# A change to a kernel

A Trainium2 kernel in raw Bass. Each change is traced through the code before it is run; then its result is given, and at the end why.

## The inputs

From the reference program:

~~~python
kernel_name = 'mk_recurrent_d2_jaxref_r8_415e50'
~~~

The reference program's inputs, by name, type and shape:

~~~text
L0_attn_x: float32 [8, 512, 128]
L0_attn_Wg: float32 [128, 128]
L0_attn_bg: float32 [128]
L0_attn_Wv: float32 [128, 128]
L0_attn_bv: float32 [128]
L0_attn_Wd: float32 [128, 128]
L0_attn_bd: float32 [128]
L0_ffn_macro_w: float32 [128, 4]
L0_ffn_micro_w: float32 [4, 128, 2]
L0_ffn_gate_w: float32 [8, 128, 256]
L0_ffn_up_w: float32 [8, 128, 256]
L0_ffn_down_w: float32 [8, 256, 128]
L1_attn_Wq: float32 [128, 128]
L1_attn_bq: float32 [128]
L1_attn_Wk: float32 [128, 128]
L1_attn_bk: float32 [128]
L1_attn_Wv: float32 [128, 128]
L1_attn_bv: float32 [128]
L1_attn_Wo: float32 [128, 128]
L1_attn_bo: float32 [128]
L1_ffn_gate_w: float32 [8, 128]
L1_ffn_w1: float32 [8, 128, 128]
L1_ffn_w2: float32 [8, 128, 128]
L1_ffn_w3: float32 [8, 128, 128]
L1_ffn_w1s: float32 [1, 128, 128]
L1_ffn_w2s: float32 [1, 128, 128]
L1_ffn_w3s: float32 [1, 128, 128]
~~~

## The kernel

This version passes the check below. Parts that the changes do not touch are left out, as marked.

~~~python
from contextlib import ExitStack
import concourse.bass as bass
from concourse import mybir
ALU = mybir.AluOpType
ACT = mybir.ActivationFunctionType
AX_X = mybir.AxisListType.X
F32 = mybir.dt.float32
I32 = mybir.dt.int32
U32 = mybir.dt.uint32
P = 128
SEQS = 8
TPS = 4
SEQ = TPS * P
TILES = SEQS * TPS
HALVES = 2
HT = TILES // HALVES
HSEQ = SEQS // HALVES
GROUPS = 4
EPG = 2
F0 = 256
FT = HT + GROUPS - 1
SORTED = HALVES * FT
ROW = P + EPG
HC = EPG * F0 // P
E1 = 8
PAIRS = E1 // 2
UNITS = PAIRS + 1
USEQ = UNITS * TPS
GU0 = EPG * F0
W0 = 2 * GU0 + HC * P
NR = GROUPS + GROUPS * EPG
RING = 3
BANKS = (0, 1, 7)
SCORE_BANKS = (6, 4, 5, 6)
LN_EPS = 1e-5
TOPK_EPS = 1e-9
ATT_EPS = 1e-6
MAGIC = float(1 << 23)
C_ID, C_LOWER, C_CAUSAL, C_ONES = (i * P for i in range(4))
C_FALL = C_CAUSAL + SEQ
C_TILE = C_FALL + E1
CONSTS = C_TILE + FT
# ... lines 43 to 45 left out
):
    ctx = ExitStack()
    with ctx:
        def sb(name, shape, dt=F32):
            return ctx.enter_context(nc.sbuf_tensor(name, shape, dt))
        def sem(name):
            return ctx.enter_context(nc.semaphore(name))
        sorted_rows = nc.dram_tensor("sorted_rows", [SORTED * P, ROW], F32, kind="Internal").ap()
        sorted_y = nc.dram_tensor("sorted_y", [SORTED * P, P], F32, kind="Internal").ap()
# ... lines 55 to 58 left out
        ps = ctx.enter_context(nc.psum_tensor("ps", [P, 8, 512], F32))
        cst = sb("cst", [P, CONSTS])
        ident = cst[:, C_ID:C_ID + P]
# ... lines 62 to 148 left out
        den = sb("den", [P, TPS])
        s1 = sb("s1", [P, TPS, P])
        sg1 = sb("sg1", [P, RING, 2 * P])
        h1 = sb("h1", [P, RING, 2 * P])
        h1T = sb("h1T", [P, 2, 2 * P])
        gf = sb("gf", [P, 2, P])
        of = sb("of", [P, 2, P])
        xo = sb("xo", [P, 2, P])
        names = """dummy_set warm x_in consts_in attn0_in attn1_in experts0_in experts1_in zeroed zero_tile pool_const
            chain vars rstds normed turned xnT_ready routed lgT_ready lg_turned scored rows_ready
            counted placed slots_ready group_ready bias0_ready bias1_ready
            rec_mm rec_act rec_x rec_scan rec_turned rec_out fused fused_out
            f_row f_turned f_w f_xT f_gate f_up f_sg f_h f_hT f_hTs f_down f_y gathered
            c_chain c_gy c_var c_rstd c_xn c_turned c_xT c_copy c_q c_k c_lin c_expq c_qkT
            c_v c_lg c_lgm c_exp c_scores c_a c_at c_num c_den c_s1
            m_gu m_sg m_h m_hT m_hTs m_y m_gf m_of m_xo""".split()
        s = {n: sem(n) for n in names}
        sorted_in = [sem(f"sorted_in{h}") for h in range(HALVES)]
        y_stored = [sem(f"y_stored{h}") for h in range(HALVES)]
        o_stored = [sem(f"o_stored{i}") for i in range(2)]
        def wait(eng, name, value):
            if not (isinstance(value, int) and value <= 0):
                eng.wait_ge(s[name] if isinstance(name, str) else name, value)
        FREE = 16
        scattered = [sem(f"scattered{h}") for h in range(HALVES)]
        def tile_of(tiles, n):
            return tiles[bass.ds(n, 1)].rearrange("o p c -> (o p) c")
        def seq_of(tiles, q):
            return tiles[:, bass.ds(q * TPS, TPS), :]
        def tile_at(tiles, n):
            return tiles[:, bass.ds(n, 1), :].rearrange("p o c -> p (o c)")
        block = ctx.enter_context(nc.Block())
        @block.sync
        def _(sp):
            for q in range(HSEQ):
                sp.dma_start(xa[:, TPS * q:TPS * (q + 1), :], x_t[q]).then_inc(s["x_in"], 16)
            sp.dma_start(cst[:, :], consts).then_inc(s["consts_in"], 16)
            sp.dma_start(r0[:, :], router0).then_inc(s["consts_in"], 16)
            sp.wait_ge(s["x_in"], 16 * HSEQ)
            for q in range(HSEQ, SEQS):
                sp.dma_start(xa[:, TPS * q:TPS * (q + 1), :], x_t[q]).then_inc(s["x_in"], 16)
            sp.dma_start(a0w[:, :], attn0_w).then_inc(s["attn0_in"], 16)
            sp.dma_start(a0b[:, :], attn0_b).then_inc(s["attn0_in"], 16)
            sp.wait_ge(s["zero_tile"], 1)
            sp.dma_start(sorted_rows.rearrange("(p n r) c -> p n (r c)", p=P, r=2),
                         zero_rows[:, :].unsqueeze(1).broadcast_to([P, SORTED // 2, 2 * ROW])).then_inc(s["zeroed"], 16)
            for to, src in ((a1w, attn1_w), (a1b, attn1_b), (wo, wo1), (bo, bo1)):
                sp.dma_start(to[:, :], src).then_inc(s["attn1_in"], 16)
            sp.dma_start(w0s[:, :], experts0).then_inc(s["experts0_in"], 16)
            sp.dma_start(vg_w[:, P:P + E1], w13[:, (2 * E1 + 2) * P:]).then_inc(s["experts1_in"], 16)
            sp.dma_start(w13s[:, :], w13[:, 0:(2 * E1 + 2) * P]).then_inc(s["experts1_in"], 16)
            sp.dma_start(w2s[:, :], w2).then_inc(s["experts1_in"], 16)
            for h in range(HALVES):
                sp.wait_ge(scattered[h], 16 * HT)
                n = slice(FT * h, FT * (h + 1))
                sp.dma_start(sorted_sb[:, n, :], rows_t[:, n, :]).then_inc(sorted_in[h], 16)
            for h in range(HALVES):
                sp.wait_ge(s["f_y"], FT * (h + 1))
                n = slice(FT * h, FT * (h + 1))
                sp.dma_start(y_t[:, n, :], sorted_sb[:, n, 0:P]).then_inc(y_stored[h], 16)
            with sp.Fori(0, SEQS) as b:
                for t in range(TPS):
                    sp.wait_ge(s["m_xo"], b * TPS + t + 1)
                    sp.dma_start(tile_of(out_t, b * TPS + t), xo[:, t % 2, :]).then_inc(o_stored[t % 2], 16)
            for par in range(2):
                sp.wait_ge(o_stored[par], FREE + 16 * TILES // 2)
            for h in range(HALVES):
                sp.wait_ge(y_stored[h], 16)
        @block.gpsimd
        def _(pool):
            pool.memset(minus_half[:, :], -0.5).then_inc(s["pool_const"], 1)
            pool.memset(zero_rows[:, :], 0.0).then_inc(s["zero_tile"], 1)
            pool.memset(vo[:, :, P:P + 1], 1.0).then_inc(s["pool_const"], 1)
            pool.memset(minus_one[:, :], -1.0).then_inc(s["pool_const"], 1)
            pool.wait_ge(s["pool_const"], 3)
            for i in range(2 * HALVES):
                pool.wait_ge(s["vars"], i + 1)
                if i >= 2:
                    pool.wait_ge(s["normed"], 2 * (i - 1))
                part = slice((i % 2) * 2 * TPS, (i % 2 + 1) * 2 * TPS)
                pool.tensor_tensor(rstd[:, part], var[:, part], minus_half[:, :], ALU.pow).then_inc(s["rstds"], 1)
            pool.wait_ge(s["zeroed"], 16)
            for h in range(HALVES):
                pool.wait_ge(s["slots_ready"], h + 1)
                pool.wait_ge(s["rows_ready"], HSEQ * (h + 1))
                for t in range(HT * h, HT * (h + 1)):
                    pool.indirect_dma_start(
                        sorted_rows, bass.IndirectOffsetOnAxis(ap=slot[:, t:t + 1], axis=0),
                        rows[:, t, :], None).then_inc(scattered[h], 16)
            def gather(b):
                if b % HSEQ == 0:
                    pool.wait_ge(y_stored[b // HSEQ], 16)
                if b > 0:
                    pool.wait_ge(s["gathered"], 16 * TPS * b)
                for t in range(TPS * b, TPS * (b + 1)):
                    pool.indirect_dma_start(
                        ya[:, t, :], None, sorted_y[0:FT * P * (b // HSEQ + 1)],
                        bass.IndirectOffsetOnAxis(ap=slot[:, t:t + 1], axis=0)).then_inc(s["gathered"], 16)
            def row_at_hand(n, par):
                wait(pool, "f_turned", n - 1)
                wait(pool, "f_w", n - 1)
                pool.tensor_copy(srow[:, par, :], tile_at(sorted_sb, n)).then_inc(s["f_row"], 1)
            def rows_at_hand(i):
                for par in range(2):
                    row_at_hand(2 * i + par, par)
            mid = FT // 2
            pool.wait_ge(sorted_in[0], 16)
            rows_at_hand(0)
            with pool.Fori(1, mid) as i:
                rows_at_hand(i)
            pool.wait_ge(sorted_in[1], 16)
            late = SORTED // 2 - HSEQ
            with pool.Fori(mid, late) as i:
                rows_at_hand(i)
            for b in range(HSEQ):
                rows_at_hand(late + b)
                gather(b)
            gather(HSEQ)
            for b in range(SEQS):
                pool.wait_ge(s["c_var"], b + 1)
                pool.tensor_tensor(rstd1[:, :], var1[:, :], minus_half[:, 0:TPS], ALU.pow).then_inc(s["c_rstd"], 1)
                if HSEQ + 1 + b < SEQS:
                    gather(HSEQ + 1 + b)
                pool.wait_ge(s["c_xT"], b + 1)
                for t in range(TPS):
                    if b > 0:
                        pool.wait_ge(s["m_gu"], USEQ * (b - 1) + UNITS * (t + 1))
                    pool.tensor_copy(xc[:, t, :], xn1T[:, t * P:(t + 1) * P]).then_inc(s["c_copy"], 1)
        @block.scalar
        def _(act):
            act.wait_ge(s["dummy_set"], 1)
            nc.scalar.activation(dummy[:, 1:2], dummy[:, 0:1], ACT.Silu).then_inc(s["warm"], 1)
            def xnT_out(h, j):
                act.wait_ge(s["turned"], HSEQ * h + j + 1)
                q = HSEQ * h + j
                nc.scalar.copy(xnT[:, q * SEQ:(q + 1) * SEQ], ps[:, j, :]).then_inc(s["xnT_ready"], 1)
            def lgT_out(h, j):
                act.wait_ge(s["routed"], HSEQ * h + j + 1)
                if HSEQ * h + j >= 2:
                    act.wait_ge(s["lg_turned"], HSEQ * h + j - 1)
                nc.scalar.copy(lgT[:, j % 2, :], ps[0:NR, 4 + j % 2, :]).then_inc(s["lgT_ready"], 1)
            for h in range(HALVES):
# ... lines 291 to 297 left out
                lgT_out(h, 3)
                act.wait_ge(s["lg_turned"], HSEQ * (h + 1))
                nc.scalar.activation(th_r[:, :, :], ps[:, 6, 0:HT * NR].rearrange("p (t r) -> p t r", r=NR),
                                     ACT.Tanh, scale=0.5).then_inc(s["scored"], 1)
                for j in range(HSEQ):
                    t = HT * h + TPS * j
                    nc.scalar.copy(rows[:, t:t + TPS, 0:P], xnb[:, TPS * j:TPS * (j + 1), :]).then_inc(s["rows_ready"], 1)
            act.wait_ge(s["bias0_ready"], 1)
            def rec_tanh(q, par):
                act.wait_ge(s["rec_mm"], q + 1)
                wait(act, "rec_scan", q - 1)
                nc.scalar.activation(tg[:, par, :], ps[:, 3 * par, :], ACT.Tanh, bias=a0bh[:, 0:1], scale=0.5)
                nc.scalar.activation(tv[:, par, :], ps[:, 3 * par + 1, :], ACT.Tanh, bias=a0b[:, 1:2])
                nc.scalar.activation(td[:, par, :], ps[:, 3 * par + 2, :], ACT.Tanh, bias=a0bh[:, 2:3],
                                     scale=0.5).then_inc(s["rec_act"], 1)
            def rec_out(q, par):
                act.wait_ge(s["rec_turned"], q + 1)
                nc.scalar.copy(seq_of(sT, q), ps[:, 6 + par, :].rearrange("p (t d) -> p t d", d=P)).then_inc(s["rec_out"], 1)
            def rec_pair(i):
                rec_tanh(2 * i, 0)
                if not (isinstance(i, int) and i == 0):
                    rec_out(2 * i - 1, 1)
                rec_tanh(2 * i + 1, 1)
                rec_out(2 * i, 0)
# ... lines 322 to 325 left out
            def sxT_out(n, par):
                act.wait_ge(s["f_turned"], n + 1)
                nc.scalar.copy(sxT[:, par, :], ps[:, 7, 0:P]).then_inc(s["f_xT"], 1)
            def gate_silu(n, par):
                act.wait_ge(s["f_gate"], n + 1)
                wait(act, "f_h", n - 1)
                nc.scalar.activation(sg0[:, par, :], ps[:, par, :], ACT.Silu).then_inc(s["f_sg"], 1)
            def h0T_out(n, par):
                act.wait_ge(s["f_hT"], n + 1)
                nc.scalar.copy(h0T[:, par, :], ps[:, 4 + par, :]).then_inc(s["f_hTs"], 1)
            def experts0_slot(n, par, before=1, after=1):
                gate_silu(n, par)
                if after:
                    sxT_out(n + 1, 1 - par)
                if before:
                    h0T_out(n - 1, 1 - par)
            sxT_out(0, 0)
            experts0_slot(0, 0, before=0)
            experts0_slot(1, 1)
            with act.Fori(1, SORTED // 2 - 1) as i:
                experts0_slot(2 * i, 0)
                experts0_slot(2 * i + 1, 1)
# ... lines 348 to 350 left out
            def front(k, u):
                if u == 0:
                    act.wait_ge(s["gathered"], 16 * TPS * (k + 1))
                    nc.scalar.activation(gy[:, :].rearrange("p (t d) -> p t d", d=P), seq_of(ya, k),
                                         ACT.Silu).then_inc(s["c_gy"], 1)
                if u == 10:
                    act.wait_ge(s["c_turned"], k + 1)
                    wait(act, "c_copy", TPS * k)
                    nc.scalar.copy(xn1T[:, :], ps[:, 4, :]).then_inc(s["c_xT"], 1)
                for at_u, i, name in ((13, 0, "c_q"), (14, 1, "c_k")):
                    if u == at_u:
                        act.wait_ge(s[name], k + 1)
                        nc.scalar.activation(linq[:, i, :], ps[:, 5 + i, :], ACT.Identity,
                                             bias=a1b1[:, i:i + 1]).then_inc(s["c_lin"], 1)
                if u == 16:
                    act.wait_ge(s["c_lin"], 2 * (k + 1))
                    for i in range(2):
                        nc.scalar.activation(expq[:, i, :], linq[:, i, :], ACT.Exp,
                                             bias=minus_one[:, 0:1]).then_inc(s["c_expq"], 1)
                    act.wait_ge(s["c_lgm"], k + 1)
                    nc.scalar.activation(e1[:, :, :], lg[:, :, :], ACT.Exp).then_inc(s["c_exp"], 1)
            def unit_silu(j, u):
                t, p = divmod(u, UNITS)
                n = USEQ * j + u
                if u == 0:
                    act.wait_ge(s["c_scores"], j + 1)
                act.wait_ge(s["m_gu"], n + 1)
                if u >= RING:
                    act.wait_ge(s["m_h"], n - 2)
                bank = ps[:, BANKS[u % RING], :]
                if p < PAIRS:
                    for e in range(2):
                        last = nc.scalar.activation(sg1[:, u % RING, e * P:(e + 1) * P], bank[:, e * P:(e + 1) * P],
                                                    ACT.Silu, scale=score[:, t, 2 * p + e:2 * p + e + 1])
                else:
                    last = nc.scalar.activation(sg1[:, u % RING, 0:P], bank[:, 0:P], ACT.Silu)
                last.then_inc(s["m_sg"], 1)
            def unit_hT(j, u):
                n = USEQ * j + u
                w = 2 * P if u % UNITS < PAIRS else P
                act.wait_ge(s["m_hT"], n + 1)
                nc.scalar.copy(h1T[:, u % 2, 0:w], ps[:, 2, 0:w]).then_inc(s["m_hTs"], 1)
            def final_silu(j, t):
                act.wait_ge(s["m_y"], USEQ * j + UNITS * (t + 1))
                nc.scalar.activation(gf[:, t % 2, :], ps[:, 3, 0:P], ACT.Silu).then_inc(s["m_gf"], 1)
            def step(k, fronts=True, tiles=True):
                for u in range(USEQ):
                    if tiles:
                        unit_silu(k - 1, u)
                        if u >= 2:
                            unit_hT(k - 1, u - 2)
                        if u >= UNITS + 2 and (u - 2) % UNITS == 0:
                            final_silu(k - 1, (u - 2) // UNITS - 1)
                    if fronts:
                        front(k, u)
                if tiles:
                    unit_hT(k - 1, USEQ - 2)
                    unit_hT(k - 1, USEQ - 1)
                    final_silu(k - 1, TPS - 1)
            act.wait_ge(s["bias1_ready"], 1)
            act.wait_ge(s["pool_const"], 3)
            step(0, tiles=False)
            with act.Fori(1, SEQS) as k:
                step(k)
            step(SEQS, fronts=False)
        @block.tensor
        def _(pe):
            pe.wait_ge(s["consts_in"], 32)
            def turn_xn(h, j):
                pe.wait_ge(s["normed"], HSEQ * h + j + 1)
                for t in range(TPS):
                    last = pe.transpose(ps[:, j, t * P:(t + 1) * P], xnb[:, TPS * j + t, :], ident)
                last.then_inc(s["turned"], 1)
            def route(h, j):
                q = HSEQ * h + j
                pe.wait_ge(s["xnT_ready"], q + 1)
                if q >= 2:
                    pe.wait_ge(s["lgT_ready"], q - 1)
                pe.matmul(ps[0:NR, 4 + j % 2, :], r0[:, :], xnT[:, q * SEQ:(q + 1) * SEQ],
                          start=True, stop=True).then_inc(s["routed"], 1)
            def turn_logits(h, j):
                pe.wait_ge(s["lgT_ready"], HSEQ * h + j + 1)
                if h > 0 and j == 0:
                    pe.wait_ge(s["scored"], h)
                for t in range(TPS):
                    c = (TPS * j + t) * NR
                    last = pe.transpose(ps[:, 6, c:c + NR], lgT[:, j % 2, t * P:(t + 1) * P], ident[0:NR, 0:NR])
                last.then_inc(s["lg_turned"], 1)
            for h in range(HALVES):
# ... lines 440 to 451 left out
                pe.wait_ge(s["counted"], h + 1)
                pe.matmul(ps[:, 7, 0:GROUPS], lower, cum[:, :, HT - 1], start=True, stop=True)
                pe.matmul(ps[:, 7, GROUPS:2 * GROUPS], ones, cum[:, :, HT - 1], start=True, stop=True).then_inc(s["placed"], 1)
            pe.wait_ge(s["attn0_in"], 32)
            def rec_project(q, par):
                wait(pe, "rec_act", q - 1)
                for i in range(3):
                    last = pe.matmul(ps[:, 3 * par + i, :], a0w[:, i * P:(i + 1) * P],
                                     xnT[:, bass.ds(q * SEQ, SEQ)], start=True, stop=True)
                last.then_inc(s["rec_mm"], 1)
            def rec_turn(q, par):
                pe.wait_ge(s["rec_scan"], q + 1)
                for t in range(TPS):
                    last = pe.transpose(ps[:, 6 + par, t * P:(t + 1) * P], scan[:, par, t * P:(t + 1) * P], ident)
                last.then_inc(s["rec_turned"], 1)
            def rec_pair(i):
                rec_project(2 * i, 0)
                if not (isinstance(i, int) and i == 0):
                    rec_turn(2 * i - 1, 1)
                rec_project(2 * i + 1, 1)
                rec_turn(2 * i, 0)
# ... lines 473 to 475 left out
            rec_turn(SEQS - 1, 1)
            pe.wait_ge(s["rec_out"], SEQS)
            pe.wait_ge(s["attn1_in"], 16 * 4)
            pe.wait_ge(s["bias1_ready"], 1)
            pe.matmul(ps[:, 6, 0:P], a1w[:, 2 * P:3 * P], wo[:, :], start=True, stop=True)
            pe.matmul(ps[:, 6, P:2 * P], bv_cols[:, :], wo[:, :], start=True, stop=True).then_inc(s["fused"], 1)
            pe.wait_ge(s["experts0_in"], 16)
            pe.wait_ge(s["group_ready"], HALVES)
            at_hand = [pe.alloc_register(f"at_hand{par}") for par in range(2)]
            behind = [pe.alloc_register(f"behind{par}") for par in range(2)]
            def group_of(reg):
                return pe.snap(reg, min_val=0, max_val=(GROUPS - 1) * W0)
            def turn_rows(n, par):
                pe.wait_ge(s["f_row"], n + 1)
                pe.transpose(ps[:, 7, 0:P], srow[:, par, 0:P], ident).then_inc(s["f_turned"], 1)
            def gate(n, par):
                g = group_of(at_hand[par])
                pe.wait_ge(s["f_xT"], n + 1)
                pe.matmul(ps[:, par, :], sxT[:, par, :], w0s[:, bass.ds(g, GU0)],
                          start=True, stop=True).then_inc(s["f_gate"], 1)
            def up(n, par):
                g = group_of(at_hand[par])
                pe.matmul(ps[:, 2 + par, :], sxT[:, par, :], w0s[:, bass.ds(g + GU0, GU0)],
                          start=True, stop=True).then_inc(s["f_up"], 1)
            def turn_h0(n, par):
                pe.wait_ge(s["f_h"], n + 1)
                for c in range(HC):
                    last = pe.transpose(ps[:, 4 + par, c * P:(c + 1) * P], h0[:, par, c * P:(c + 1) * P], ident)
                last.then_inc(s["f_hT"], 1)
            def down(n, par):
                g = group_of(behind[par])
                pe.wait_ge(s["f_hTs"], n + 1)
                wait(pe, "f_y", n)
                for c in range(HC):
                    last = pe.matmul(ps[:, 6, 0:P], h0T[:, par, c * P:(c + 1) * P],
                                     w0s[:, bass.ds(g + 2 * GU0 + c * P, P)], start=(c == 0), stop=(c == HC - 1))
                last.then_inc(s["f_down"], 1)
            def experts0_slot(n, par, before=2, after=1):
                gate(n, par)
                if before > 1:
                    down(n - 2, par)
                pe.reg_mov(behind[par], at_hand[par])
                if after:
                    turn_rows(n + 1, 1 - par)
                up(n, par)
                if after:
                    pe.reg_load(at_hand[1 - par], group[0:1, bass.ds(n + 1, 1)])
                if before > 0:
                    turn_h0(n - 1, 1 - par)
            pe.reg_load(at_hand[0], group[0:1, 0:1])
            turn_rows(0, 0)
            pe.wait_ge(s["fused_out"], 1)
            experts0_slot(0, 0, before=0)
            experts0_slot(1, 1, before=1)
            with pe.Fori(1, SORTED // 2 - 1) as i:
                experts0_slot(2 * i, 0)
                experts0_slot(2 * i + 1, 1)
# ... lines 533 to 539 left out
            def front(k, u):
                if u == 9:
                    pe.wait_ge(s["c_xn"], k + 1)
                    for t in range(TPS):
                        last = pe.transpose(ps[:, 4, t * P:(t + 1) * P], xn1[:, t, :], ident)
                    last.then_inc(s["c_turned"], 1)
                if u == 11:
                    pe.wait_ge(s["c_xT"], k + 1)
                    wait(pe, "c_s1", k)
                    pe.matmul(ps[:, 5, :], a1w[:, 0:P], xn1T[:, :], start=True, stop=True).then_inc(s["c_q"], 1)
                if u == 12:
                    pe.matmul(ps[:, 6, :], a1w[:, P:2 * P], xn1T[:, :], start=True, stop=True).then_inc(s["c_k"], 1)
                for at_u, bank, pair in ((12, 4, 0), (14, 5, 1)):
                    if u == at_u:
                        if pair:
                            pe.wait_ge(s["c_lin"], 2 * k + 1)
                        for t in (2 * pair, 2 * pair + 1):
                            o = (t % 2) * (P + E1)
                            last = pe.matmul(ps[:, bank, o:o + P + E1], xn1T[:, t * P:(t + 1) * P], vg_w[:, :],
                                             start=True, stop=True)
                        last.then_inc(s["c_v"], 1)
            def scores(k, sr):
                if sr == 0:
                    pe.wait_ge(s["c_qkT"], 2 * (k + 1))
                    pe.wait_ge(s["c_lg"], 2 * (k + 1))
                if sr == 3:
                    pe.wait_ge(s["c_at"], TPS * k + 1)
                pe.matmul(ps[:, SCORE_BANKS[sr], 0:SEQ - sr * P], kT[:, sr * P:(sr + 1) * P], qT[:, sr * P:SEQ],
                          start=True, stop=True).then_inc(s["c_a"], 1)
            def attend(j):
                pe.wait_ge(s["c_at"], TPS * (j + 1))
                for c in range(TPS):
                    o = (c % 2) * (P + 1)
                    for sr in range(c + 1):
                        last = pe.matmul(ps[:, 5 + c // 2, o:o + P + 1], at[:, sr, c * P:(c + 1) * P], vo[:, sr, :],
                                         start=(sr == 0), stop=(sr == c))
                last.then_inc(s["c_num"], 1)
            def unit_gu(j, u):
                t, p = divmod(u, UNITS)
                w = 4 * P if p < PAIRS else 2 * P
                if p == 0:
                    pe.wait_ge(s["c_copy"], TPS * j + t + 1)
                if u >= RING:
                    pe.wait_ge(s["m_h"], USEQ * j + u - RING + 1)
                pe.matmul(ps[:, BANKS[u % RING], 0:w], xc[:, t, :], w13s[:, 4 * P * p:4 * P * p + w],
                          start=True, stop=True).then_inc(s["m_gu"], 1)
            def unit_turn(j, u):
                n = USEQ * j + u
                pe.wait_ge(s["m_h"], n + 1)
                if u > 0:
                    pe.wait_ge(s["m_hTs"], n)
                for e in range(2 if u % UNITS < PAIRS else 1):
                    last = pe.transpose(ps[:, 2, e * P:(e + 1) * P], h1[:, u % RING, e * P:(e + 1) * P], ident)
                last.then_inc(s["m_hT"], 1)
            def unit_down(j, u):
                t, p = divmod(u, UNITS)
                n = USEQ * j + u
                pe.wait_ge(s["m_hTs"], n + 1)
                if p == 0:
                    pe.wait_ge(s["m_gf"], FREE + TPS * j + t)
                for e in range(2 if p < PAIRS else 1):
                    last = pe.matmul(ps[:, 3, 0:P], h1T[:, u % 2, e * P:(e + 1) * P],
                                     w2s[:, (2 * p + e) * P:(2 * p + e + 1) * P],
                                     start=(p == 0 and e == 0), stop=(p == PAIRS))
                last.then_inc(s["m_y"], 1)
            def step(k, fronts=True, tiles=True):
                for u in range(USEQ):
                    if tiles:
                        unit_gu(k - 1, u)
                        if u == 1:
                            attend(k - 1)
                        if u >= 2:
                            unit_turn(k - 1, u - 2)
                        if u >= 3:
                            unit_down(k - 1, u - 3)
                    if fronts:
                        front(k, u)
                if fronts:
                    scores(k, 0)
                    scores(k, 1)
                if tiles:
                    unit_turn(k - 1, USEQ - 2)
                    unit_down(k - 1, USEQ - 3)
                if fronts:
                    scores(k, 2)
                    scores(k, 3)
                if tiles:
                    unit_turn(k - 1, USEQ - 1)
                    unit_down(k - 1, USEQ - 2)
                    unit_down(k - 1, USEQ - 1)
            step(0, tiles=False)
            with pe.Fori(1, SEQS) as k:
                step(k)
            step(SEQS, fronts=False)
        @block.vector
        def _(dve):
            chain = [0]
            def link(ins):
                chain[0] += 1
                ins.then_inc(s["chain"], 1)
                dve.wait_ge(s["chain"], chain[0])
            nc.vector.memset(dummy[:, :], 0.0).then_inc(s["dummy_set"], 1)
            dve.sem_inc(s["m_gf"], FREE)
            for par in range(2):
                dve.sem_inc(o_stored[par], FREE)
            def stats(h):
                dve.wait_ge(s["x_in"], 16 * HSEQ * (h + 1))
                for i in range(2):
                    r = range(2 * TPS * i, 2 * TPS * (i + 1))
                    for t in r:
                        last = nc.vector.bn_stats(st[:, t, :], xa[:, HT * h + t, :])
                    link(last)
                    for t in r:
                        last = nc.vector.bn_aggr(mv[:, t, :], st[:, t, :])
                    link(last)
                    nc.vector.tensor_scalar(var[:, r.start:r.stop], mv[:, r.start:r.stop, 1], LN_EPS, None,
                                            ALU.add).then_inc(s["vars"], 1)
            def normalise(h):
                if h > 0:
                    dve.wait_ge(s["turned"], HSEQ * h)
                    dve.wait_ge(s["rows_ready"], HSEQ * h)
                for j in range(HSEQ):
                    if j % 2 == 0:
                        dve.wait_ge(s["rstds"], 2 * h + j // 2 + 1)
                    for t in range(TPS * j, TPS * (j + 1)):
                        last = nc.vector.tensor_scalar(xnb[:, t, :], xa[:, HT * h + t, :], mv[:, t, 0:1], rstd[:, t:t + 1],
                                                       ALU.subtract, ALU.mult)
                    last.then_inc(s["normed"], 1)
            def slots(h):
                dve.wait_ge(s["scored"], h + 1)
                link(nc.vector.tensor_scalar(sc_r[:, :, :], th_r[:, :, :], 0.5, 0.5, ALU.mult, ALU.add))
                macro = sc_r[:, :, 0:GROUPS]
                micro = sc_r[:, :, GROUPS:NR].rearrange("p t (g e) -> p t g e", e=EPG)
                to_groups = [P, HT, GROUPS]
                link(nc.vector.tensor_reduce(best[:, :], macro, AX_X, ALU.max))
                link(nc.vector.tensor_tensor(ohg[:, :, :], macro, best[:, :].unsqueeze(2).broadcast_to(to_groups), ALU.is_ge))
                link(nc.vector.tensor_tensor(ohg[:, :, :], ohg[:, :, :],
# ... lines 677 to 724 left out
            dve.wait_ge(s["attn0_in"], 32)
            nc.vector.tensor_scalar(a0bh[:, :], a0b[:, :], 0.5, None, ALU.mult).then_inc(s["bias0_ready"], 1)
            dve.wait_ge(s["attn1_in"], 16 * 4)
            nc.vector.tensor_scalar(a1b1[:, :], a1b[:, 0:2], 1.0, None, ALU.add)
            nc.vector.tensor_scalar(bv_cols[:, :], ones, a1b[:, 2:3], None, ALU.mult).then_inc(s["bias1_ready"], 1)
            slots(1)
            def rec_scan(q, par):
                dve.wait_ge(s["rec_act"], q + 1)
                nc.vector.tensor_scalar(td[:, par, :], td[:, par, :], 0.499, 0.5, ALU.mult, ALU.add).then_inc(s["rec_x"], 1)
                nc.vector.scalar_tensor_tensor(tg[:, par, :], tg[:, par, :], 1.0, tv[:, par, :],
                                               ALU.add, ALU.mult).then_inc(s["rec_x"], 1)
                dve.wait_ge(s["rec_x"], 2 * q + 2)
                wait(dve, "rec_turned", q - 1)
                nc.vector.tensor_tensor_scan(scan[:, par, :], td[:, par, :], tg[:, par, :], 0.0,
                                             ALU.mult, ALU.add).then_inc(s["rec_scan"], 1)
            def rec_pair(i):
                rec_scan(2 * i, 0)
                rec_scan(2 * i + 1, 1)
# ... lines 743 to 748 left out
            def weights(n, par):
                dve.wait_ge(s["f_row"], n + 1)
                wait(dve, "f_h", n - 1)
                nc.vector.tensor_copy(sw[:, par, :], srow[:, par, P:ROW]).then_inc(s["f_w"], 1)
            def hidden(n, par):
                dve.wait_ge(s["f_sg"], n + 1)
                wait(dve, "f_hT", n - 1)
                dve.wait_ge(s["f_w"], n + 1)
                dve.wait_ge(s["f_up"], n + 1)
                for e in range(EPG):
                    c = slice(e * F0, (e + 1) * F0)
                    last = nc.vector.scalar_tensor_tensor(h0[:, par, c], sg0[:, par, c], sw[:, par, e:e + 1],
                                                          ps[:, 2 + par, c], ALU.mult, ALU.mult)
                last.then_inc(s["f_h"], 1)
            def result(n):
                dve.wait_ge(s["f_down"], n + 1)
                nc.vector.tensor_copy(tile_at(sorted_sb, n)[:, 0:P], ps[:, 6, 0:P]).then_inc(s["f_y"], 1)
            def experts0_slot(n, par, before=2, after=1):
                if after:
                    weights(n + 1, 1 - par)
                if before > 1:
                    result(n - 2)
                hidden(n, par)
# ... lines 772 to 781 left out
            R_AT = (1, 1, 0, 0, 1, 1, 0, 0, 0, 0, 0, 0, 0, 0, 0, 1, 0, 4, 4, 8)
            R_STEPS = sum(R_AT)
            def front(k, u):
                n = [R_STEPS * k + sum(R_AT[:u])]
                def then(ins):
                    n[0] = n[0] + 1
                    ins.then_inc(s["c_chain"], 1)
                    dve.wait_ge(s["c_chain"], n[0])
# ... lines 790 to 811 left out
                for at_u, bank, pair in ((13, 4, 0), (15, 5, 1)):
                    if u == at_u:
                        dve.wait_ge(s["c_v"], 2 * k + pair + 1)
                        two = ps[:, bank, 0:2 * (P + E1)].rearrange("p (t c) -> p t c", c=P + E1)
                        nc.vector.tensor_tensor(vo[:, 2 * pair:2 * pair + 2, 0:P], two[:, :, 0:P],
                                                bv_wo[:, :].unsqueeze(1).broadcast_to([P, 2, P]), ALU.add)
                        nc.vector.tensor_copy(lg[:, 2 * pair:2 * pair + 2, :], two[:, :, P:P + E1]).then_inc(s["c_lg"], 1)
                if u == 15:
                    dve.wait_ge(s["c_lg"], 2 * (k + 1))
                    then(nc.vector.tensor_reduce(rm[:, :], lg[:, :, :], AX_X, ALU.max))
                    nc.vector.tensor_tensor(lg[:, :, :], lg[:, :, :], rm[:, :].unsqueeze(2).broadcast_to(by_expert),
                                            ALU.subtract).then_inc(s["c_lgm"], 1)
                for i, at_u in enumerate((16, 17)):
                    if u == at_u:
                        dve.wait_ge(s["c_expq"], 2 * k + i + 1)
                        nc.vector.scalar_tensor_tensor((qT, kT)[i][:, :], expq[:, i, :], 1.0, linq[:, i, :],
                                                       ALU.min, ALU.max).then_inc(s["c_qkT"], 1)
                if u == 17:
                    dve.wait_ge(s["c_exp"], k + 1)
# ... lines 831 to 834 left out
                for at_u, src, oh in ((18, pr, oh1), (19, rq, oh2)):
                    if u == at_u:
                        if oh is oh2:
                            then(nc.vector.scalar_tensor_tensor(rq[:, :, :], oh1[:, :, :], -2.0, pr[:, :, :], ALU.mult, ALU.add))
                            then(nc.vector.tensor_reduce(rm[:, :], rq[:, :, :], AX_X, ALU.max))
                        then(nc.vector.tensor_tensor(oh[:, :, :], src[:, :, :], rm[:, :].unsqueeze(2).broadcast_to(by_expert), ALU.is_ge))
                        then(nc.vector.tensor_tensor(oh[:, :, :], oh[:, :, :], fall.unsqueeze(1).broadcast_to(by_expert), ALU.mult))
                        then(nc.vector.tensor_reduce(rs[:, :], oh[:, :, :], AX_X, ALU.max))
                        then(nc.vector.tensor_tensor(oh[:, :, :], oh[:, :, :], rs[:, :].unsqueeze(2).broadcast_to(by_expert), ALU.is_equal))
                if u == 19:
                    then(nc.vector.tensor_tensor(oh1[:, :, :], oh1[:, :, :], oh2[:, :, :], ALU.add))
                    then(nc.vector.tensor_tensor(pr[:, :, :], pr[:, :, :], oh1[:, :, :], ALU.mult))
                assert not isinstance(k, int) or n[0] == R_STEPS * k + sum(R_AT[:u + 1]), (u, n)
            def scores_out(k):
                nc.vector.tensor_copy(score[:, :, :], pr[:, :, :]).then_inc(s["c_scores"], 1)
            def masked(k, sr):
                dve.wait_ge(s["c_a"], TPS * k + sr + 1)
                w = SEQ - sr * P
                nc.vector.tensor_tensor(at[:, sr, sr * P:SEQ], ps[:, SCORE_BANKS[sr], 0:w], cst[:, C_CAUSAL:C_CAUSAL + w],
                                        ALU.mult).then_inc(s["c_at"], 1)
            def attention(j):
                dve.wait_ge(s["c_num"], j + 1)
                for i in range(2):
                    nc.vector.tensor_scalar(den[:, 2 * i:2 * i + 2],
                                            ps[:, 5 + i, 0:2 * (P + 1)].rearrange("p (t c) -> p t c", c=P + 1)[:, :, P],
                                            ATT_EPS, None, ALU.add).then_inc(s["c_den"], 1)
                dve.wait_ge(s["c_den"], 3 * j + 2)
                nc.vector.reciprocal(den[:, :], den[:, :]).then_inc(s["c_den"], 1)
                dve.wait_ge(s["c_den"], 3 * j + 3)
                for c in range(TPS):
                    o = (c % 2) * (P + 1)
                    last = nc.vector.scalar_tensor_tensor(s1[:, c, :], ps[:, 5 + c // 2, o:o + P], den[:, c:c + 1], bo[:, :],
                                                          ALU.mult, ALU.add)
                last.then_inc(s["c_s1"], 1)
            def unit(j, u):
                t, p = divmod(u, UNITS)
                n = USEQ * j + u
                w = 2 * P if p < PAIRS else P
                bank = ps[:, BANKS[u % RING], :]
                dve.wait_ge(s["m_sg"], n + 1)
                if u >= RING:
                    dve.wait_ge(s["m_hT"], n - 2)
                for e in range(w // P):
                    c = slice(e * P, (e + 1) * P)
                    last = nc.vector.scalar_tensor_tensor(
                        h1[:, u % RING, c], sg1[:, u % RING, c], score[:, t, 2 * p + e:2 * p + e + 1] if p < PAIRS else 1.0,
                        bank[:, w + e * P:w + (e + 1) * P], ALU.mult, ALU.mult)
                last.then_inc(s["m_h"], 1)
            def final(j, t):
                par = t % 2
                m = TPS * j + t
                dve.wait_ge(s["m_gf"], FREE + m + 1)
                nc.vector.tensor_tensor(of[:, par, :], gf[:, par, :], s1[:, t, :], ALU.mult).then_inc(s["m_of"], 1)
                dve.wait_ge(s["m_of"], m + 1)
                dve.wait_ge(o_stored[par], FREE + 16 * (2 * j + t // 2))
                nc.vector.tensor_tensor(xo[:, par, :], of[:, par, :], tile_at(xa, m), ALU.add).then_inc(s["m_xo"], 1)
            def step(k, fronts=True, tiles=True):
                for u in range(USEQ):
                    if tiles:
                        unit(k - 1, u)
                        if u == 3:
                            attention(k - 1)
                        if u >= UNITS + 2 and (u - 2) % UNITS == 0:
                            final(k - 1, (u - 2) // UNITS - 1)
                    if fronts:
                        front(k, u)
                if fronts:
                    scores_out(k)
                    for sr in range(TPS):
                        masked(k, sr)
                if tiles:
                    final(k - 1, TPS - 1)
            step(0, tiles=False)
            with dve.Fori(1, SEQS) as k:
                step(k)
            step(SEQS, fronts=False)
def kernel(**inputs):
    import numpy as np
    import concourse.bacc as bacc
    from concourse import mybir as mb
    from concourse.bass_utils import run_bass_kernel_spmd
    f = {k: np.asarray(v) for k, v in inputs.items()}
    cat = np.concatenate
    consts = np.zeros((P, CONSTS), np.float32)
    consts[:, C_ID:C_ID + P] = np.eye(P)
    consts[:, C_LOWER:C_LOWER + P] = np.triu(np.ones((P, P)), 1)
    consts[:, C_CAUSAL:C_CAUSAL + P] = np.triu(np.ones((P, P)))
    consts[:, C_ONES:C_FALL] = 1.0
    consts[:, C_FALL:C_FALL + E1] = np.arange(E1, 0, -1)
    consts[:, C_TILE:C_TILE + FT] = np.arange(FT)
    def columns(*names):
        return np.stack([f[n] for n in names], axis=1)
    ge = lambda w: w.reshape(GROUPS, EPG, P, F0).transpose(2, 0, 1, 3).reshape(P, GROUPS, EPG * F0)
    down = f["L0_ffn_down_w"].reshape(GROUPS, HC, P, P).transpose(2, 0, 1, 3).reshape(P, GROUPS, -1)
    experts0 = cat([ge(f["L0_ffn_gate_w"]), ge(f["L0_ffn_up_w"]), down], axis=2).reshape(P, -1)
    micro = f["L0_ffn_micro_w"].transpose(1, 0, 2).reshape(P, -1)
    pairs = lambda w: w.reshape(PAIRS, 2, P, P).transpose(2, 0, 1, 3).reshape(P, PAIRS, 2 * P)
    w13 = cat([cat([pairs(f["L1_ffn_w1"]), pairs(f["L1_ffn_w3"])], axis=2).reshape(P, -1),
               f["L1_ffn_w1s"][0], f["L1_ffn_w3s"][0], f["L1_ffn_gate_w"].T], axis=1)
    w2 = cat([f["L1_ffn_w2"].transpose(1, 0, 2).reshape(P, -1), f["L1_ffn_w2s"][0]], axis=1)
    arrays = {
        "x": f["L0_attn_x"],
        "consts": consts,
        "router0": cat([f["L0_ffn_macro_w"], micro], axis=1),
        "attn0_w": cat([f["L0_attn_Wg"].T, f["L0_attn_Wv"].T, f["L0_attn_Wd"].T], axis=1),
        "attn0_b": columns("L0_attn_bg", "L0_attn_bv", "L0_attn_bd"),
        "experts0": experts0,
        "attn1_w": cat([f["L1_attn_Wq"].T, f["L1_attn_Wk"].T, f["L1_attn_Wv"]], axis=1),
        "attn1_b": columns("L1_attn_bq", "L1_attn_bk", "L1_attn_bv"),
        "wo1": f["L1_attn_Wo"].T,
        "bo1": np.tile(f["L1_attn_bo"], (P, 1)),
        "w13": w13,
        "w2": w2,
    }
    nc = bacc.Bacc("TRN2", target_bir_lowering=False, num_devices=1)
    named, args = {}, []
    for name, a in arrays.items():
        a = np.ascontiguousarray(a)
        named[f"in_{name}"] = a
        args.append(nc.dram_tensor(f"in_{name}", a.shape, mb.dt.from_np(a.dtype), kind="ExternalInput").ap())
    args.append(nc.dram_tensor("out_x", arrays["x"].shape, mb.dt.from_np(arrays["x"].dtype), kind="ExternalOutput").ap())
    gated_recurrent_moe_two_layers(nc, *args)
    r = run_bass_kernel_spmd(nc, [named], core_ids=[0])
    return r.results[0]["out_x"]
~~~

## The check

Each version is built for the chip and then run in the instruction-level simulator with its race detector on. The run must end, and the outputs must be finite and agree with the reference within bounds. A version can fail by a data race, a semaphore race, a deadlock, NaN or inf, wrong values, a read of memory that it has not written, or a refusal by the build. The simulator fills memory that was never written with NaN and refuses most reads of bytes that still belong to an earlier tile. The race detector takes semaphore waits and drains, with what follows from them, as order. Queue order serves between TensorE's matmuls and transposes, except in the row-tile case below; on another engine it does not order a compute instruction's write after an earlier compute instruction's read, whatever the distance. It also counts as data races, when nothing orders them, two engines on one PSUM bank and 32-partition quadrant, reads included; two matmuls from different row tiles of one tiling mode into one bank and quadrant; and two Pool instructions in which different Q7 cores both read or both write the same 16 partitions, the cores being counted from each operand's start partition. A wait on an engine's compute instruction covers its earlier compute instructions. Most reads of SBUF or PSUM bytes last written under another tensor's name are refused, padding included.

## Change 1, to the kernel above

~~~diff
--- before.py
+++ after.py
@@ -177,6 +177,12 @@
             return tiles[:, bass.ds(q * TPS, TPS), :]
         def tile_at(tiles, n):
             return tiles[:, bass.ds(n, 1), :].rearrange("p o c -> p (o c)")
+        def before_in_ring(j, u):
+            if u >= RING:
+                return USEQ * j + u - RING + 1
+            if isinstance(j, int) and j == 0:
+                return 0
+            return USEQ * (j - 1) + max(v for v in range(USEQ) if v % RING == u) + 1
         block = ctx.enter_context(nc.Block())
         @block.sync
         def _(sp):
@@ -375,8 +381,7 @@
                 if u == 0:
                     act.wait_ge(s["c_scores"], j + 1)
                 act.wait_ge(s["m_gu"], n + 1)
-                if u >= RING:
-                    act.wait_ge(s["m_h"], n - 2)
+                wait(act, "m_h", before_in_ring(j, u))
                 bank = ps[:, BANKS[u % RING], :]
                 if p < PAIRS:
                     for e in range(2):
@@ -392,27 +397,31 @@
                 nc.scalar.copy(h1T[:, u % 2, 0:w], ps[:, 2, 0:w]).then_inc(s["m_hTs"], 1)
             def final_silu(j, t):
                 act.wait_ge(s["m_y"], USEQ * j + UNITS * (t + 1))
+                if t >= 2:
+                    act.wait_ge(s["m_of"], TPS * j + t - 1)
+                else:
+                    wait(act, "m_of", TPS * j + t - 1)
                 nc.scalar.activation(gf[:, t % 2, :], ps[:, 3, 0:P], ACT.Silu).then_inc(s["m_gf"], 1)
-            def step(k, fronts=True, tiles=True):
+            def step(k, fronts=True, tiles=True, before=True):
                 for u in range(USEQ):
                     if tiles:
                         unit_silu(k - 1, u)
-                        if u >= 2:
+                        if before or u >= 2:
                             unit_hT(k - 1, u - 2)
-                        if u >= UNITS + 2 and (u - 2) % UNITS == 0:
+                        if (u - 2) % UNITS == 0 and (before or u > 2):
                             final_silu(k - 1, (u - 2) // UNITS - 1)
                     if fronts:
                         front(k, u)
-                if tiles:
-                    unit_hT(k - 1, USEQ - 2)
-                    unit_hT(k - 1, USEQ - 1)
-                    final_silu(k - 1, TPS - 1)
             act.wait_ge(s["bias1_ready"], 1)
             act.wait_ge(s["pool_const"], 3)
             step(0, tiles=False)
-            with act.Fori(1, SEQS) as k:
+            step(1, before=False)
+            with act.Fori(2, SEQS) as k:
                 step(k)
             step(SEQS, fronts=False)
+            unit_hT(SEQS - 1, USEQ - 2)
+            unit_hT(SEQS - 1, USEQ - 1)
+            final_silu(SEQS - 1, TPS - 1)
         @block.tensor
         def _(pe):
             pe.wait_ge(s["consts_in"], 32)
@@ -561,7 +570,6 @@
             def scores(k, sr):
                 if sr == 0:
                     pe.wait_ge(s["c_qkT"], 2 * (k + 1))
-                    pe.wait_ge(s["c_lg"], 2 * (k + 1))
                 if sr == 3:
                     pe.wait_ge(s["c_at"], TPS * k + 1)
                 pe.matmul(ps[:, SCORE_BANKS[sr], 0:SEQ - sr * P], kT[:, sr * P:(sr + 1) * P], qT[:, sr * P:SEQ],
@@ -579,17 +587,15 @@
                 w = 4 * P if p < PAIRS else 2 * P
                 if p == 0:
                     pe.wait_ge(s["c_copy"], TPS * j + t + 1)
-                if u >= RING:
-                    pe.wait_ge(s["m_h"], USEQ * j + u - RING + 1)
+                wait(pe, "m_h", before_in_ring(j, u))
                 pe.matmul(ps[:, BANKS[u % RING], 0:w], xc[:, t, :], w13s[:, 4 * P * p:4 * P * p + w],
                           start=True, stop=True).then_inc(s["m_gu"], 1)
             def unit_turn(j, u):
                 n = USEQ * j + u
                 pe.wait_ge(s["m_h"], n + 1)
-                if u > 0:
-                    pe.wait_ge(s["m_hTs"], n)
+                wait(pe, "m_hTs", n)
                 for e in range(2 if u % UNITS < PAIRS else 1):
-                    last = pe.transpose(ps[:, 2, e * P:(e + 1) * P], h1[:, u % RING, e * P:(e + 1) * P], ident)
+                    last = pe.transpose(ps[:, 2, e * P:(e + 1) * P], h1[:, u % USEQ % RING, e * P:(e + 1) * P], ident)
                 last.then_inc(s["m_hT"], 1)
             def unit_down(j, u):
                 t, p = divmod(u, UNITS)
@@ -602,35 +608,30 @@
                                      w2s[:, (2 * p + e) * P:(2 * p + e + 1) * P],
                                      start=(p == 0 and e == 0), stop=(p == PAIRS))
                 last.then_inc(s["m_y"], 1)
-            def step(k, fronts=True, tiles=True):
+            def step(k, fronts=True, tiles=True, before=True):
                 for u in range(USEQ):
                     if tiles:
                         unit_gu(k - 1, u)
-                        if u == 1:
+                        if before or u >= 2:
+                            unit_turn(k - 1, u - 2)
+                        if 1 <= u <= TPS:
+                            scores(k - 1, u - 1)
+                        if before or u >= 3:
+                            unit_down(k - 1, u - 3)
+                        if u == TPS + 2:
                             attend(k - 1)
-                        if u >= 2:
-                            unit_turn(k - 1, u - 2)
-                        if u >= 3:
-                            unit_down(k - 1, u - 3)
                     if fronts:
                         front(k, u)
-                if fronts:
-                    scores(k, 0)
-                    scores(k, 1)
-                if tiles:
-                    unit_turn(k - 1, USEQ - 2)
-                    unit_down(k - 1, USEQ - 3)
-                if fronts:
-                    scores(k, 2)
-                    scores(k, 3)
-                if tiles:
-                    unit_turn(k - 1, USEQ - 1)
-                    unit_down(k - 1, USEQ - 2)
-                    unit_down(k - 1, USEQ - 1)
             step(0, tiles=False)
-            with pe.Fori(1, SEQS) as k:
+            step(1, before=False)
+            with pe.Fori(2, SEQS) as k:
                 step(k)
             step(SEQS, fronts=False)
+            unit_turn(SEQS - 1, USEQ - 2)
+            unit_down(SEQS - 1, USEQ - 3)
+            unit_turn(SEQS - 1, USEQ - 1)
+            unit_down(SEQS - 1, USEQ - 2)
+            unit_down(SEQS - 1, USEQ - 1)
         @block.vector
         def _(dve):
             chain = [0]
@@ -872,8 +873,7 @@
                 w = 2 * P if p < PAIRS else P
                 bank = ps[:, BANKS[u % RING], :]
                 dve.wait_ge(s["m_sg"], n + 1)
-                if u >= RING:
-                    dve.wait_ge(s["m_hT"], n - 2)
+                wait(dve, "m_hT", before_in_ring(j, u))
                 for e in range(w // P):
                     c = slice(e * P, (e + 1) * P)
                     last = nc.vector.scalar_tensor_tensor(
@@ -884,30 +884,30 @@
                 par = t % 2
                 m = TPS * j + t
                 dve.wait_ge(s["m_gf"], FREE + m + 1)
-                nc.vector.tensor_tensor(of[:, par, :], gf[:, par, :], s1[:, t, :], ALU.mult).then_inc(s["m_of"], 1)
+                nc.vector.tensor_tensor(of[:, par, :], gf[:, par, :], s1[:, t % TPS, :], ALU.mult).then_inc(s["m_of"], 1)
                 dve.wait_ge(s["m_of"], m + 1)
                 dve.wait_ge(o_stored[par], FREE + 16 * (2 * j + t // 2))
                 nc.vector.tensor_tensor(xo[:, par, :], of[:, par, :], tile_at(xa, m), ALU.add).then_inc(s["m_xo"], 1)
-            def step(k, fronts=True, tiles=True):
+            def step(k, fronts=True, tiles=True, before=True):
                 for u in range(USEQ):
                     if tiles:
                         unit(k - 1, u)
-                        if u == 3:
+                        if 1 <= u <= TPS:
+                            masked(k - 1, u - 1)
+                        if u == TPS + 3:
                             attention(k - 1)
-                        if u >= UNITS + 2 and (u - 2) % UNITS == 0:
+                        if (u - 2) % UNITS == 0 and (before or u > 2):
                             final(k - 1, (u - 2) // UNITS - 1)
                     if fronts:
                         front(k, u)
                 if fronts:
                     scores_out(k)
-                    for sr in range(TPS):
-                        masked(k, sr)
-                if tiles:
-                    final(k - 1, TPS - 1)
             step(0, tiles=False)
-            with dve.Fori(1, SEQS) as k:
+            step(1, before=False)
+            with dve.Fori(2, SEQS) as k:
                 step(k)
             step(SEQS, fronts=False)
+            final(SEQS - 1, TPS - 1)
 def kernel(**inputs):
     import numpy as np
     import concourse.bacc as bacc
~~~

### Trace

1. Hunks in order.
- `before_in_ring(j, u)`: the count for the previous user of a three-slot ring, across sequences.
- ACT `unit_silu`: the `m_h` wait uses it (sg1, banks 0, 1, 7).
- ACT `final_silu`: new `m_of` wait (gf). `step`: hT and the final silu run on into the next step; trip 1 is peeled, the tail moves out.
- PE `scores`: the `c_lg` wait goes.
- PE `unit_gu`, `unit_turn`: ring waits, `u % USEQ % RING`.
- PE `step`: scores(k-1) move to u=1..4, `attend` from u=1 to u=6 (banks 4, 5, 6).
- DVE `unit`: `m_hT` wait (h1). `final`: `s1[:, t % TPS, :]`.
- DVE `step`: `masked` to u=1..4, `attention` from u=3 to u=7, final(t=3) to the next step's u=2.

2. Ring counts. USEQ=20, RING=3. For u=0,1,2 the largest v with v%3==u is 18, 19, 17, so the counts are 20(j-1)+19, +20, +18. Slot 0 is last used by unit 18, slot 1 by 19, slot 2 by 17, which agrees. For integer j=0 the value is 0 and `wait` skips it. For u>=3 it is 20j+u-2, as before. Banks 0, 1, 7, sg1 and h1 follow these counts.

3. Negative units. `unit_turn(j,-2)`: n=20j-2, slot -2%20%3 = 18%3 = 0, width from -2%5=3 (a pair). `unit_hT(j,-1)`: -1%5=4 (width P), h1T slot 1, same as 19%2. `unit_down(j,-3)`: divmod gives t=-1, p=2, as unit 17 has p=2, and h1T slot 1 = 17%2. The `p == 0` wait is met only at u'=0, 5, 10, 15. These agree.

4. Does h1T get overwritten early? `unit_hT(u)` waits for turn(u), issued at u+2; down(u-2) is issued at u+1 on the same PE queue. MATMULs complete in program order as the Trainium skill's TensorE page states, so this closes. The tail order turn 18, down 17, turn 19, down 18, down 19 keeps it.

5. Can the wrapped order hang? Step k, j=k-1. PE u=0: gu(0) needs m_h 20(j-1)+19, done by DVE in the previous step. turn(-2) needs hT of unit 17, at ACT u=19 of that step. PE u=1: turn(-1) needs hT(-2), ACT u=0. PE u=2: turn(0), scores 1, down(-1), the last needing hT(-1), ACT u=1. ACT u=2 then runs final_silu(t=-1) with m_y>=20j, met by down(-1). DVE u=2 final(-1) needs m_gf FREE+4j, then PE u=3 down(0) needs the same count. scores(3) at u=4 needs c_at 4j+1 from `masked` at DVE u=1. attend at PE u=6 needs all four masks, at DVE u=4. No cycle appears.

6. Is removing `c_lg` safe? scores(j,0) waits c_qkT 2(j+1). On DVE those increments come at u=16 and 17, after the c_lg instructions at u=13 and 15; a wait on an engine's compute instruction covers its earlier compute instructions. The ACT reads of banks 5 and 6 precede c_expq, which DVE waited for. Banks 4, 5, 6 are free, so this closes.

7. Later writers. front(k) transposes into bank 4 at u=9, after attend waited c_at 4(j+1), so bank 4 has been read. Banks 5 and 6 are read by attention(j); the front's u=11 waits `wait(pe, "c_s1", k)`, with k=j+1. qT and kT are rewritten at DVE u=16, 17, after masked waited every c_a. vo is rewritten at u=13, after attention waited c_num. at is rewritten in the next step, after that same wait.

8. gf, of, xo. For t=-1: m=4j-1, par 1, m_of>=4j-2 frees gf slot 1; the previous user is m=4j-3, whose count is 4j-2. o_stored[1] wants FREE+16(2j-1), and 2j-1 earlier odd tiles exist. s1 index -1%4=3. At u=2, `dve.wait_ge(s["m_of"], m + 1)` finishes that s1 read before attention rewrites s1 at u=7. Closed.

9. s1, written then read on DVE. attention(j) ends with four `scalar_tensor_tensor(s1[:, c, :], ...)` and only `last.then_inc(s["c_s1"], 1)`. At TPS+3=7, `if u == TPS + 3: attention(k - 1)` is followed directly by `if (u - 2) % UNITS == 0`, and 5%5==0, so final(j, 0) runs in the same iteration. front(k,7) comes after both. Its first instruction reads `s1[:, t % TPS, :]`, t=0.

What waits lie between? Only `dve.wait_ge(s["m_gf"], FREE + m + 1)`. Does it imply the s1 write? final_silu(j,0) waits m_y 20j+5, from down(4). That needs hT(4), turn(4) and m_h 20j+5, hence DVE unit 4. PE before down(4) at u=7 also issued gu(7) (m_h 20j+5) and turn(5) (m_h 20j+6), hence unit 5. ACT u=7 had unit_silu(7) with m_h 20j+5 and hT(5). attend's wait reaches only `masked`. All these DVE instructions precede attention, which follows unit(7). Nothing on this path waits for c_s1 or a later DVE count.

10. Did the old order have this cover? attention stood at u=3, before unit 4. The chain m_gf ← m_y 20j+5 ← turn(4) ← m_h 20j+5 covers unit 4 and, on the same engine, the earlier s1 writes. Moving attention past unit 7 removes that implied order.

11. Does DVE queue order close it? The Trainium skill's VectorE page says its DRAIN does not make a same-engine read-after-write safe, and treats a semaphore as needed. It also reports that one intervening op removed the stale read on hardware, and three s1 instructions do follow s1[:,0]. That is a measured timing fact; the detector takes waits and drains as order, and none exists here. The nearby code also waits on its own c_den and m_of for such reads. So the s1 pair stays unordered, first in step(1), j=0.

12. Other tiles: t=1 at u=12 needs down(9), which covers unit 9, after attention; t=2 and t=3 likewise. score is rewritten after the `then` waits at u=18, 19. The left-out front lines run after final(0) at u=7, or at u<=6 before attention, so they cannot order this pair.

13. Weighing: ring counts, negative indices, PSUM handovers and progress all close. The one open place is s1[:,0], written by attention and read at once by final(0) with no wait reaching c_s1. It is present in every trip, so the forecast is a data race on SBUF; the remaining doubt is whether the detector accepts in-queue write-then-read on VectorE at a distance of four instructions.

Verdict before the run: it fails with a data race (chance of passing: 17 in 100).

### Result

The version failed with a data race.

~~~text
RaceCondition: Single-core race (core 0)
READ(s1) without proper synchronization with prior op WRITE(s1) which is DVE instruction #426, but this READ is only synchronized with DVE instructions through #425.
Prior Instruction I-3003 : DVE TensorScalarPtr wait:S[c_den]>=3 out=[dt.float32@s1_set:[[512, 128], [1, 128]]] in=[dt.float32@ps_set+2560:[[4096, 128], [1, 128]], dt.float32@den_set:[[4, 128], [1, 1]], dt.float32@bo_set:[[128, 128], [1, 128]]] op0=AluOpType.mult reverse0=False op1=AluOpType.add reverse1=False apply_transpose=False is_tensor_scalar_addr=False is_scalar_tensor_tensor=True is_tensor_tensor_scan=False negate_second_output=False 
Current Instruction I-3008 : DVE TensorTensor wait:S[m_gf]>=17 out=[dt.float32@of_set:[[256, 128], [1, 128]]] in=[dt.float32@gf_set:[[256, 128], [1, 128]], dt.float32@s1_set:[[512, 128], [1, 128]]] op=AluOpType.mult  update:S[m_of]++1
~~~

## Trying a fix

Step 9 of the trace found this fault. I-3003 (DVE #426) is `attention(0)` writing `s1[:, 0, :]` from bank 5; I-3008 is `final(0, 0)` reading it behind `m_gf` 17, FREE + 0 + 1. Order reaches only #425. The repair is to supply a wait on `c_s1` before that read.

~~~diff
--- before.py
+++ after.py
@@ -885,4 +885,6 @@
                 m = TPS * j + t
                 dve.wait_ge(s["m_gf"], FREE + m + 1)
+                if t == 0:
+                    dve.wait_ge(s["c_s1"], j + 1)
                 nc.vector.tensor_tensor(of[:, par, :], gf[:, par, :], s1[:, t % TPS, :], ALU.mult).then_inc(s["m_of"], 1)
                 dve.wait_ge(s["m_of"], m + 1)
~~~

`attention(j)` increments `c_s1` once, on its last s1 write, so j + 1 covers all four writes. It stands earlier in the same queue and needs nothing from `final(j, 0)`, so the wait cannot close a cycle. Tiles 1 to 3 follow later in the queue, and t = -1 reads the already ordered previous sequence. The remaining risk is a second fault in the wrapped rings or the left-out lines, which the first race hid. Chance of passing: 88 in 100.

The patched version passed the check.

The passing run confirms that the `c_s1` wait orders the read behind all four s1 writes, and that progress holds with the removed `c_lg` wait still gone. The patched version was not run on a chip. The patch cures the fault and keeps the whole change. The same wait at the end of `attention` would serve.

## Why change 1 failed

The deciding rule comes from the check: it takes waits and drains as order, and DVE queue order does not stand in for them in a write followed by a read. Before the change, `attention` stood at u=3, ahead of unit 4, whose `m_h` lay on the path to `m_gf`.

Chip: not run. The VectorE page calls a same-engine read-after-write unsafe without a semaphore, but measured that one intervening op removed the stale read. Here three intervene, so harm is unsettled.

The trace in hindsight. The forecast before the run was right, and by the true cause. Steps 9 and 10 decided it and hold. The result settles the doubt in step 13: the detector does reject a VectorE write-then-read in queue, here with three s1 writes between. Step 6, which closed the removed `c_lg` wait through `c_qkT`, was tested in the failing run only as far as the race let it go; the patched version runs every sequence without that wait and passes, which bears the step out. That run also agrees with the closed ring counts, negative indices and wrapped order. Step 12 reasoned about the left-out front lines from their placement, not their content; the pass shows no fault there.

To carry over. When a producer is moved later in a software pipeline, and its consumer is on another engine or on the same engine other than TensorE, recount which of its instructions the consumer's existing waits still reach; an order implied through another engine's chain may now end before the producer.
